# A change to a kernel

A Trainium2 kernel in raw Bass. Each change is traced through the code before it is run; then its result is given, and at the end why.

## The inputs

From the reference program:

~~~python
kernel_name = 'mk_adaln_d1_jaxref_r8_e18a4b'
~~~

The reference program's inputs, by name, type and shape:

~~~text
L0_attn_x: float32 [2, 1024, 256]
L0_attn_Wq: float32 [256, 256]
L0_attn_Wk: float32 [256, 256]
L0_attn_Wv: float32 [256, 256]
L0_attn_Wg1: float32 [256, 16]
L0_attn_Wg2: float32 [16, 256]
L0_attn_bg2: float32 [256]
L0_attn_Wgate: float32 [256, 256]
L0_attn_norm_w: float32 [16]
L0_attn_Wo: float32 [256, 256]
L0_ffn_gate_w: float32 [8, 256]
L0_ffn_expert_fc1: float32 [8, 176, 256]
L0_ffn_expert_fc2: float32 [8, 176, 256]
L0_ffn_expert_proj: float32 [8, 256, 176]
L0_ffn_shared_fc1: float32 [704, 256]
L0_ffn_shared_fc2: float32 [704, 256]
L0_ffn_shared_proj: float32 [256, 704]
L0_ffn_shared_gate_w: float32 [1, 256]
L0_c: float32 [2, 256]
L0_wmod: float32 [256, 1536]
~~~

## The kernel

This version passes the check below. Parts that the changes do not touch are left out, as marked.

~~~python
from contextlib import ExitStack
import concourse.bass as bass
from concourse import mybir
F32 = mybir.dt.float32
U32 = mybir.dt.uint32
I32 = mybir.dt.int32
ALU = mybir.AluOpType
ACT = mybir.ActivationFunctionType
AX_X = mybir.AxisListType.X
P = 128
BATCH, SEQ, HID = 2, 1024, 256
HEADS, HEAD = 16, 16
CHUNK = 64
LOWR = 16
GATE_NORM = 16.0
EPS = 1e-5
NE, TOPK, FE, FS = 8, 2, 176, 704
TOK = BATCH * SEQ
KC = HID // P
NTILE = TOK // P
BLK = 512
NBLK = TOK // BLK
BPB = SEQ // BLK
TPB = BLK // P
CPB = BLK // CHUNK
NPAIR = P // 32
FEH = FE // 2
FTS = (FS + P - 1) // P
ETILES = 40
EGRP = 8
XPAIRS = EGRP // 2
XS_ROWS = ETILES * P
NROUT = NE + 1
SCALE = HEAD ** -0.5
SH_F = [(f * P, min(P, FS - f * P)) for f in range(FTS)]
def unit_order():
    units = [("MODC", 0, 0)]
    def both(kind, blk):
        units.extend([(kind, blk, 0), (kind, blk, 1)])
    def fill(s, place):
        for part, blk, i in FILL.get((s, place), ()):
            units.extend([("SA", blk, i), ("SB", blk, i)] if part == "U" else [("SD", blk, i)])
# ... lines 43 to 89 left out
SHARED_PARTS = [(kind, blk, i) for blk in range(NBLK - 1)
                for kind, n in (("U", FTS), ("D", 2)) for i in range(n)]
FILL_PLACES = [(4, "gates", 1), (4, "half", 1), (4, "second", 1), (4, "norm", 4), (4, "stats", 2), (4, "ln", 3),
               (4, "transposed", 2), (4, "top2", 1), (4, "scatter", len(SHARED_PARTS))]
FILL = {}
# ... lines 95 to 97 left out
UNITS = unit_order()
TURN = {key: n for n, key in enumerate(UNITS)}
def free_dims(ap, dims):
    return bass.AP(ap.tensor, ap.offset, [list(ap.ap[0])] + [list(d) for d in dims])
def adaln_moe(nc, x, cT, wmod, wq, wk, wv, wg1, wg2, bg2, wgate, norm_w, wo,
              router, e_up, e_down, s_up, s_down, out):
    with ExitStack() as ctx:
        def sb(name, shape, dt=F32):
            return ctx.enter_context(nc.sbuf_tensor(name, shape, dt))
        def ps(name, shape):
            return ctx.enter_context(nc.psum_tensor(name, shape, F32))
        def sem(name):
            return ctx.enter_context(nc.semaphore(name))
        xs_dram = nc.dram_tensor("xs_sorted", (XS_ROWS, HID), F32, kind="Internal").ap()
        ys_dram = nc.dram_tensor("ys_sorted", (XS_ROWS, HID), F32, kind="Internal").ap()
        work = [ps("work0", [P, 512]), ps("work1", [P, 512])]
        at_ps = [ps(f"at_ps{j}", [P, 512]) for j in range(NPAIR)]
        o_ps = [ps("o_even", [P, 512]), ps("o_odd", [P, 512])]
        x_sb = sb("x_sb", [P, NTILE, HID])
        xn = sb("xn", [P, TPB, HID])
        xn2 = sb("xn2", [P, TPB, HID])
        h2tok = sb("h2tok", [P, NTILE, HID])
        h2T = sb("h2T", [P, 2, KC, BLK])
        hT = sb("hT", [P, KC, BLK])
        tT = sb("tT", [33, BLK])
        za = sb("za", [P, KC, BLK])
        h2T_of = [h2T[:, 0, :, :], h2T[:, 1, :, :], za[:, :, :], hT[:, :, :]]
        ktok = xn2[:, :, :].rearrange("p t (g c) -> p t g c", g=KC)
        gk = sb("gk", [P, KC, BLK])
        er_pos = sb("er_pos", [P, KC, BLK])
        er_neg = sb("er_neg", [P, KC, BLK])
        arena = sb("arena", [P, 12288])
        taken = [0]
        def part(n):
            taken[0] += n
            assert taken[0] <= 12288
            return arena[:, taken[0] - n:taken[0]]
# ... lines 135 to 166 left out
        csb = sb("csb", [P, KC, BATCH])
        csil = sb("csil", [P, KC, BATCH])
        sgn, mag = (sq[:, b, :].rearrange("p (b c) -> p b c", b=BATCH) for b in range(2))
        csil_b = sg[:, 0, 0, :].rearrange("p (k b n) -> p k b n", k=KC, b=BATCH)
        yflat = yT[:, :, :].rearrange("p k n -> p (k n)")
        onehot = yflat[:, 0:256].rearrange("p (k t e) -> p k t e", k=TOPK, t=NTILE)
        picked, dlog, posf = (yflat[:, i:i + P].rearrange("p (t e) -> p t e", t=NTILE) for i in (256, 384, 512))
        tot, incl, base = (yflat[:, i:i + P].rearrange("p (e t) -> p e t", e=NE) for i in (640, 768, 896))
        tge = sg[:, 1, 0, 0:ETILES * NE].rearrange("p (i e) -> p i e", e=NE)
        pprod = sg[:, 1, 1, 0:P].rearrange("p (t e) -> p t e", t=NTILE)
        wq_sb, wk_sb, wv_sb, wgate_sb, wo_sb = (sb(n, [P, KC, HID]) for n in
                                                ("wq_sb", "wk_sb", "wv_sb", "wgate_sb", "wo_sb"))
        wg1_sb = sb("wg1_sb", [P, KC, LOWR])
        wg2_sb = sb("wg2_sb", [33, HID])
        nw_sb = sb("nw_sb", [P, 1])
        rout_sb = sb("rout_sb", [P, KC, NROUT])
        sup_sb = sb("sup_sb", [P, KC, 2, FS])
        sdn_sb = sb("sdn_sb", [P, FTS, HID])
        ident = sb("ident", [P, P])
        tri = sb("tri", [P, P])
        ones = sb("ones", [P, P])
        bd16 = sb("bd16", [P, P])
        pmask = sb("pmask", [P, 32])
        qsel = sb("qsel", [P, 2])
        causal = sb("causal", [P, 2 * NPAIR, CHUNK])
        eps_c = sb("eps_c", [P, 1])
# ... lines 193 to 225 left out
        ld_c, ld_mod, ld_wg, ld_wgate, ld_wv, ld_wk, ld_wq, ld_wo, ld_rout, ld_sh, ld_ex = (
            sem(n) for n in ("ld_c", "ld_mod", "ld_wg", "ld_wgate", "ld_wv", "ld_wk", "ld_wq",
                             "ld_wo", "ld_rout", "ld_sh", "ld_ex"))
        xs_zero = sem("xs_zero")
        const_pool, const_dve, zero_ready = sem("const_pool"), sem("const_dve"), sem("zero_ready")
        unit_full = sem("unit_full")
        dve_step, act_step, pool_step = sem("dve_step"), sem("act_step"), sem("pool_step")
        csil_ready, csilb_ready, modc_ready, modr_ready, rows_ready = (
            sem(n) for n in ("csil_ready", "csilb_ready", "modc_ready", "modr_ready", "rows_ready"))
        ln_var, ln_rstd = [sem("ln1_var"), sem("ln2_var")], [sem("ln1_rstd"), sem("ln2_rstd")]
        xn_ready, ht_ready, tt_ready = sem("xn_ready"), sem("ht_ready"), sem("tt_ready")
# ... lines 237 to 260 left out
        comb_done, out_stored = sem("comb_done"), [sem(f"out_stored{i}") for i in range(TPB)]
        def released(key):
            kind, blk, j = key
            return {
                "MODC": [(modc_ready, 2)],
                "MODR": [(modr_ready, 2 * blk + j + 1)],
                "XT": [(ht_ready, 2 * blk + j + 1)],
                "LR": [(tt_ready, blk + 1)],
                "Z": [(zabs_done, 2 * blk + j + 1), (zmin_done, 2 * blk + j + 1)],
                "G": [(sg_ready, 2 * blk + j + 1)],
                "V": [(v_ready, 2 * blk + j + 1)],
                "K": [(kh_ready, 2 * blk + j + 1)],
                "WO": [(woev_done, 2 * blk + j + 1)],
                "Q": [(qeo_ready, 4 * blk + 2 * j + 2)],
                "KT": [(ktok_ready, 2 * blk + j + 1)],
                "KV": [(kvin_ready, 2 * blk + j + 1)],
                "HT": [(h2T_ready, 2 * blk + j + 1)],
                "RT": [(logit_ready, blk + 1)],
                "SA": [(silu_done, FTS * blk + j + 1)],
                "SB": [(hs_ready, FTS * blk + j + 1)],
                "SD": [(shev_done, 2 * blk + j + 1)],
            }[kind]
        def bank(key):
            return work[TURN[key] % 2]
        def wait_unit(eng, key):
            eng.wait_ge(unit_full, TURN[key] + 1)
        class Steps:
            def __init__(self, eng, s):
                self.eng, self.s, self.n = eng, s, 0
            def did(self, ins):
                self.n += 1
                ins.then_inc(self.s, 1)
                return self.n
            def sync(self):
                self.eng.wait_ge(self.s, self.n)
        block = ctx.enter_context(nc.Block())
        @block.sync
        def _(sp):
            sp.dma_start(x_sb[:, 0:TPB, :], x[0:BLK, :].rearrange("(t p) c -> p t c", p=P)).then_inc(ld_x[0], 16)
            sp.dma_start(csb[:, :, :], cT).then_inc(ld_c, 16)
            sp.dma_start(wmod_sb, wmod.rearrange("(k p) n -> p k n", p=P)).then_inc(ld_mod, 16)
            sp.dma_start(wg1_sb[:, :, :], wg1.rearrange("(k p) n -> p k n", p=P)).then_inc(ld_wg, 16)
            sp.wait_ge(zero_ready, 3)
            sp.dma_start(wg2_sb[0:LOWR, :], wg2).then_inc(ld_wg, 16)
            sp.dma_start(wg2_sb[32:33, :], bg2.rearrange("(a n) -> a n", a=1)).then_inc(ld_wg, 16)
            for w_sb, w, s in ((wgate_sb, wgate, ld_wgate), (wv_sb, wv, ld_wv), (wk_sb, wk, ld_wk),
                               (wq_sb, wq, ld_wq)):
                sp.dma_start(w_sb[:, :, :], w.rearrange("(k p) n -> p k n", p=P)).then_inc(s, 16)
            for i in range(1, NBLK):
                sp.dma_start(x_sb[:, i * TPB:(i + 1) * TPB, :],
                             x[i * BLK:(i + 1) * BLK, :].rearrange("(t p) c -> p t c", p=P)).then_inc(ld_x[i], 16)
            sp.dma_start(wo_sb[:, :, :], wo.rearrange("(k p) n -> p k n", p=P)).then_inc(ld_wo, 16)
            for h in range(P // HEAD):
                sp.dma_start(nw_sb[h * HEAD:(h + 1) * HEAD, :],
                             norm_w.rearrange("(p a) -> p a", a=1)).then_inc(ld_wo, 16)
            sp.dma_start(rout_sb[:, :, :], router.rearrange("(k p) n -> p k n", p=P)).then_inc(ld_rout, 16)
            sp.dma_start(sup_sb[:, :, :, :].rearrange("p k a f -> p k (a f)"),
                         s_up.rearrange("(k p) n -> p k n", p=P)).then_inc(ld_sh, 16)
            sp.dma_start(sdn_sb[:, 0:FTS - 1, :],
                         s_down[0:(FTS - 1) * P, :].rearrange("(f p) n -> p f n", p=P)).then_inc(ld_sh, 16)
            sp.dma_start(sdn_sb[0:FS - (FTS - 1) * P, FTS - 1, :], s_down[(FTS - 1) * P:FS, :]).then_inc(ld_sh, 16)
            sp.wait_ge(zero_ready, 5)
            for i in range(ETILES // 4):
                sp.dma_start(xs_dram[i * BLK:(i + 1) * BLK, :].rearrange("(t p) c -> p t c", p=P),
                             atm_zero).then_inc(xs_zero, 16)
            sp.wait_ge(set_used, 2 * NBLK)
            for e in range(NE):
                sp.dma_start(eup[:, e, :, :], e_up[e].rearrange("(k p) n -> p k n", p=P)).then_inc(ld_ex, 16)
                sp.dma_start(edn[0:FEH, e, :, :], e_down[e].rearrange("(k p) n -> p k n", p=FEH)).then_inc(ld_ex, 16)
            sp.wait_ge(xs_ready, 16 * TOPK * NTILE)
            def load_pair(q, slot):
                sp.dma_start(xt[:, slot, :, :],
                             xs_dram[bass.ds(q * (2 * P), 2 * P), :].rearrange("(t p) c -> p t c", p=P)
                             ).then_inc(ld_xt[slot], 16)
            def store_pair(q, slot):
                sp.wait_ge(y_out, q * 2 + 2)
                sp.dma_start(ys_dram[bass.ds(q * (2 * P), 2 * P), :].rearrange("(t p) c -> p t c", p=P),
                             yout[:, slot, :, :]).then_inc(ys_stored[slot], 16)
            for q in range(XPAIRS):
                load_pair(q, q)
            with sp.Fori(0, ETILES // EGRP - 1) as grp:
                for u in range(XPAIRS):
                    store_pair(grp * XPAIRS + u, u % 2)
                    sp.wait_ge(xt_full, grp * EGRP + 2 * u + 2)
                    load_pair(grp * XPAIRS + u + XPAIRS, u)
            for u in range(XPAIRS):
                store_pair(ETILES // 2 - XPAIRS + u, u % 2)
            for t in range(NTILE):
                sp.wait_ge(comb_done, t + 1)
                sp.dma_start(out[t * P:(t + 1) * P, :], fin[:, t % TPB, :]).then_inc(out_stored[t % TPB], 16)
            for s in out_stored:
                sp.wait_ge(s, 16 * (NTILE // TPB))
        @block.gpsimd
        def _(pool):
            g = nc.gpsimd
            steps = Steps(pool, pool_step)
            steps.did(g.memset(tT[:, :], 0.0))
            g.memset(wg2_sb[:, :], 0.0).then_inc(zero_ready, 1)
            steps.sync()
            pool.wait_ge(zero_ready, 1)
            g.memset(tT[32:33, :], 1.0).then_inc(zero_ready, 1)
            pool.wait_ge(zero_ready, 2)
            g.memset(eps_c[:, :], EPS).then_inc(zero_ready, 1)
            g.memset(vpad, 0.0).then_inc(zero_ready, 1)
            g.memset(atm, 0.0).then_inc(zero_ready, 1)
            steps.did(g.memset(decay[:, :, :, :], 0.0))
            steps.did(g.memset(ident[:, :], 0.0))
            for m in (ones, tri, bd16, causal):
                steps.did(g.memset(m[:, :] if m is not causal else m[:, :, :], 1.0 if m is not bd16 else 1.0 / HEAD))
            steps.did(g.memset(rowreset[:, :, :], 1.0))
            steps.did(g.memset(resets[:, :], 1.0))
            steps.sync()
            steps.did(g.affine_select(out=ident[:, :], in_=ident[:, :], compare_op=ALU.not_equal, fill=1.0,
                                      base=0, pattern=[[-1, P]], channel_multiplier=1))
            steps.did(g.affine_select(out=tri[:, :], in_=tri[:, :], compare_op=ALU.is_gt, fill=0.0,
                                      base=0, pattern=[[1, P]], channel_multiplier=-1))
            bd_v = bd16[:, :].rearrange("p (h v) -> p h v", v=HEAD)
            steps.did(g.affine_select(out=bd_v, in_=bd_v, compare_op=ALU.is_ge, fill=0.0,
                                      base=0, pattern=[[-HEAD, P // HEAD], [0, HEAD]], channel_multiplier=1))
            steps.sync()
            steps.did(g.affine_select(out=bd_v, in_=bd_v, compare_op=ALU.is_ge, fill=0.0,
                                      base=HEAD - 1, pattern=[[HEAD, P // HEAD], [0, HEAD]], channel_multiplier=-1))
            for e in range(2):
                half = causal[CHUNK * e:CHUNK * (e + 1), :, :]
                steps.sync()
                steps.did(g.affine_select(out=half, in_=half, compare_op=ALU.is_ge, fill=0.0,
                                          base=0, pattern=[[0, 2 * NPAIR], [1, CHUNK]], channel_multiplier=-1))
            steps.sync()
            steps.did(g.memset(rowreset[:, :, 0:1], 0.0))
            steps.did(g.memset(resets[:, :].rearrange("p (c l) -> p c l", l=CHUNK)[:, :, 0:1], 0.0))
            steps.did(g.iota(iota_i[:, :], [[1, ETILES]], base=0, channel_multiplier=0))
            steps.sync()
            for j in range(NPAIR):
                q = slice(32 * j, 32 * j + 32)
                steps.did(g.tensor_scalar(pmask[q, :], bd16[q, 32 * j:32 * j + 32], float(HEAD), None, ALU.mult))
                steps.sync()
            g.tensor_scalar(qsel[:, :], pmask[:, :].rearrange("p (h v) -> p h v", v=HEAD)[:, :, 0], SCALE, None,
                            ALU.mult).then_inc(const_pool, 1)
            def tokens_of_chunks(ap, e):
                return ap.rearrange("p g (t h l) -> p g t h l", t=TPB, h=2)[:, :, :, e, :]
            for s in range(NBLK + 1):
                if s >= 1:
                    b = s - 1
                    for e in range(2):
                        pool.wait_ge(rms_ready, 2 * b + e + 1)
                        if e == 0:
                            pool.wait_ge(sg_ready, 2 * b + 2)
                        m = sq[:, e, :].rearrange("p (g t l) -> p g t l", g=KC, t=TPB)
                        g.tensor_tensor(m, m, tokens_of_chunks(sg[:, b % 2, :, :], e), ALU.mult).then_inc(m_ready, 1)
                if s < NBLK:
                    for gr in range(KC):
                        pool.wait_ge(qeo_ready, 4 * s + 2 * gr + 2)
                        g.tensor_tensor(qf[:, gr, :].rearrange("p (c l) -> p c l", c=CPB), qeo[:, gr, :, 0, :],
                                        qeo[:, gr, :, 1, :], ALU.add).then_inc(qf_ready, 1)
                    pool.wait_ge(fac_ready, 2 * s + 2)
                    if s >= 1:
                        pool.wait_ge(state_ready, s)
                    k = steps.did(g.tensor_tensor(f_all[:, :, :], f_base[:, :, :], f_last[:, :, :], ALU.mult))
                    steps.sync()
# ... lines 420 to 425 left out
                    steps.sync()
                    pool.wait_ge(state_ready, s + 1)
                    first = 1 if s % BPB == 0 else 0
                    ins = g.tensor_tensor(
# ... lines 430 to 436 left out
                    ins.then_inc(tst_ready, 1)
                    pool.wait_ge(tst_ready, s + 1)
            pool.wait_ge(xs_zero, 16 * (ETILES // 4))
            pool.wait_ge(posu_ready, 1)
            pool.wait_ge(h2tok_ready, NBLK)
            for k in range(TOPK):
                for t in range(NTILE):
                    g.indirect_dma_start(out=xs_dram, out_offset=bass.IndirectOffsetOnAxis(ap=pos_u[:, k, t:t + 1], axis=0),
                                         in_=h2tok[:, t, :], in_offset=None).then_inc(xs_ready, 16)
            for s in ys_stored:
                pool.wait_ge(s, 16 * (ETILES // 4))
            for t in range(NTILE):
                if t >= 4:
                    pool.wait_ge(comb_done, t - 3)
                for k in range(TOPK):
                    g.indirect_dma_start(out=gath_sb[k][:, t % 4, :], out_offset=None, in_=ys_dram,
                                         in_offset=bass.IndirectOffsetOnAxis(ap=pos_u[:, k, t:t + 1], axis=0)
                                         ).then_inc(gath[t % 4], 16)
        def shared_act(act, a, blk):
            for f in range(FTS):
                silu_up(act, a, blk, f)
        def silu_up(act, a, blk, f):
            m = SH_F[f][1]
            if blk >= 1 and f == 0:
                wait_unit(act, ("SD", blk - 1, 1))
            wait_unit(act, ("SA", blk, f))
            a.activation(hs[0:m, f, :], bank(("SA", blk, f))[0:m, :], ACT.Silu).then_inc(silu_done, 1)
        @block.scalar
        def _(act):
# ... lines 466 to 469 left out
            def exp_ln_tables():
                a.preload_act_table_set("natural_log_exp_and_others")
            def silu_tables():
                a.preload_act_table_set("silu_and_others")
            exp_ln_tables()
            act.wait_ge(zero_ready, 3)
            def rstd_of(which, n, at):
                act.wait_ge(ln_var[which], n)
                steps.did(a.activation(lnv[:, which, :], mv[:, which, :, 1], ACT.Ln, bias=eps_c[:, 0:1]))
                steps.sync()
                a.activation(rstd[:, which, :], lnv[:, which, :], ACT.Exp, scale=-0.5).then_inc(ln_rstd[which], 1)
            rstd_of(0, 1, 0)
            def evac_mod_rows(b, h):
                wait_unit(act, ("MODR", b, h))
                a.activation(rows[:, b, 2 * h:2 * h + 2, :].rearrange("p a n -> p (a n)"),
                             bank(("MODR", b, h))[:, :], ACT.Copy).then_inc(modr_ready, 1)
            def fill(s, place):
                for kind, blk, f in FILL.get((s, place), ()):
                    if kind == "U":
                        silu_up(act, a, blk, f)
            def evac_h2T(b):
                for k in range(KC):
                    wait_unit(act, ("HT", b, k))
                    a.activation(h2T_of[b][:, k, :], bank(("HT", b, k))[:, :], ACT.Copy).then_inc(h2T_ready, 1)
            def sgate_exp(b):
                act.wait_ge(logit_ready, b + 1)
                a.activation(sgate_e[:, b * TPB:(b + 1) * TPB], logits[:, b * TPB:(b + 1) * TPB, NE], ACT.Exp,
                             scale=-1.0).then_inc(sge_ready, 1)
            def evac_v(s, jj):
                wait_unit(act, ("V", s, jj))
                for t in range(2):
                    ins = a.activation(free_dims(vpad[:, 2 * jj + t, 0, 0:1], [[64, KC * NPAIR], [48, 2], [1, HEAD]]),
                                       bank(("V", s, jj))[:, t * HID:(t + 1) * HID]
                                       .rearrange("p (r h v) -> p r h v", h=2, v=HEAD), ACT.Copy)
                ins.then_inc(v_ready, 1)
            def evac_xT(s):
                row = s // BPB
                for k in range(KC):
                    wait_unit(act, ("XT", s, k))
                    a.activation(hT[:, k, :], bank(("XT", s, k))[:, :], ACT.Identity,
                                 bias=cols[:, 0, k, row:row + 1], scale=cols[:, 1, k, row:row + 1]).then_inc(ht_ready, 1)
            def evac_low_rank(s):
                wait_unit(act, ("LR", s, 0))
                a.activation(tT[0:LOWR, :], bank(("LR", s, 0))[0:LOWR, :], ACT.Copy).then_inc(tt_ready, 1)
            def z_abs(s):
                for gr in range(KC):
                    wait_unit(act, ("Z", s, gr))
                    a.activation(za[:, gr, :], bank(("Z", s, gr))[:, :], ACT.Abs).then_inc(zabs_done, 1)
            def softplus(s):
                act.wait_ge(zabs_done, 2 * s + 2)
                steps.did(a.activation(za[:, :, :], za[:, :, :], ACT.Exp, scale=-1.0))
                steps.sync()
                a.activation(za[:, :, :], za[:, :, :], ACT.Ln, bias=1.0).then_inc(zln_done, 1)
            def gate_exps(s):
                for gr in range(KC):
                    act.wait_ge(r_ready, 2 * s + gr + 1)
# ... lines 526 to 536 left out
            def out_squares(b):
                act.wait_ge(set_used, 2 * b + 2)
                for e in range(2):
                    if b >= 1:
                        act.wait_ge(y_ready, 2 * b)
                    else:
                        act.wait_ge(rows_ready, 1)
                    a.activation(sq[:, e, :], o_ps[e][:, :], ACT.Square).then_inc(sq_ready, 1)
            def out_rms(b):
                for e in range(2):
                    act.wait_ge(ms_full, 2 * b + e + 1)
                    a.activation(sq[:, e, :], at_ps[e][:, :], ACT.Ln, bias=eps_c[:, 0:1]).then_inc(mln_done, 1)
                for e in range(2):
                    act.wait_ge(mln_done, 2 * b + e + 1)
                    a.activation(sq[:, e, :], sq[:, e, :], ACT.Exp, scale=-0.5).then_inc(rms_ready, 1)
# ... lines 552 to 559 left out
            for s in range(NBLK + 1):
# ... lines 561 to 566 left out
                if s < NBLK:
                    if s >= 2:
                        act.wait_ge(m_ready, 2 * (s - 1))
                    for gr in range(KC):
                        wait_unit(act, ("G", s, gr))
                        a.activation(sg[:, s % 2, gr, :], bank(("G", s, gr))[:, :], ACT.Silu).then_inc(sg_ready, 1)
                fill(s, "gates")
                fills = [place for place in ("half", "second") if FILL.get((s, place))]
# ... lines 575 to 578 left out
                if s < NBLK:
                    if b >= 0:
                        act.wait_ge(set_used, 2 * b + 1)
                    else:
                        act.wait_ge(zero_ready, 4)
                    evac_v(s, 0)
                fill(s, "half")
# ... lines 586 to 628 left out
            def evac_rows(i, u):
                act.wait_ge(xt_full, i + 1)
                a.activation(xT[:, u % 2, :], at_ps[u % 2][:, 0:KC * P], ACT.Copy).then_inc(xT_ready, 1)
            def expert_silu(i, u):
                act.wait_ge(up_full, i + 1)
                a.activation(esil[:, u % 2, :], at_ps[2 + u % 2][:, 0:FE], ACT.Silu).then_inc(esilu_done, 1)
            evac_rows(0, 0)
            def group(i0, last=False):
                for u in range(EGRP):
                    expert_silu(i0 + u, u)
                    if not (last and u == EGRP - 1):
                        evac_rows(i0 + u + 1, u + 1)
# ... lines 641 to 703 left out
        def _(dve):
            v = nc.vector
            steps = Steps(dve, dve_step)
            def ln_stats(which, tile0):
                for t in range(TPB):
                    steps.did(v.bn_stats(stats[:, which, t, :], x_sb[:, tile0 + t, :]))
                steps.sync()
                for t in range(TPB - 1):
                    steps.did(v.bn_aggr(mv[:, which, t, :], stats[:, which, t, :]))
                steps.sync()
                v.bn_aggr(mv[:, which, TPB - 1, :], stats[:, which, TPB - 1, :]).then_inc(ln_var[which], 1)
            def ln_rows(which, n, dst, tile0, last_sem):
                dve.wait_ge(ln_rstd[which], n)
                steps.did(v.scalar_tensor_tensor(out=nmr[:, which, :], in0=mv[:, which, :, 0], scalar=-1.0,
                                                 in1=rstd[:, which, :], op0=ALU.mult, op1=ALU.mult))
                steps.sync()
                for t in range(TPB):
                    ins = v.tensor_scalar(dst[:, t, :], x_sb[:, tile0 + t, :], rstd[:, which, t:t + 1],
                                          nmr[:, which, t:t + 1], ALU.mult, ALU.add)
                    if last_sem is not None and t == TPB - 1:
                        ins.then_inc(last_sem, 1)
                    else:
                        steps.did(ins)
# ... lines 727 to 751 left out
            def scale_wo():
                dve.wait_ge(ld_wo, 16 * 9)
                for k in range(KC):
                    steps.did(v.tensor_scalar(wo_sb[:, k, :], wo_sb[:, k, :], nw_sb[:, 0:1], None, ALU.mult))
                steps.sync()
                v.engine_nop().then_inc(rows_ready, 1)
            def mult_up(blk, f):
                m = SH_F[f][1]
                dve.wait_ge(silu_done, FTS * blk + f + 1)
                wait_unit(dve, ("SB", blk, f))
                v.tensor_tensor(hs[0:m, f, :], bank(("SB", blk, f))[0:m, :], hs[0:m, f, :], ALU.mult).then_inc(hs_ready, 1)
# ... lines 763 to 781 left out
            def fill(s, place):
                for kind, blk, i in FILL.get((s, place), ()):
                    (mult_up if kind == "U" else add_down)(blk, i)
            def evac_logits(b):
                tl = slice(b * TPB, (b + 1) * TPB)
                wait_unit(dve, ("RT", b, 0))
                v.tensor_copy(logits[:, tl, :], bank(("RT", b, 0))[:, 0:TPB * NROUT].rearrange("p (t e) -> p t e", t=TPB)
                              ).then_inc(logit_ready, 1)
            def top_two(b):
                dve.wait_ge(logit_ready, b + 1)
                for t in range(b * TPB, (b + 1) * TPB):
                    steps.did(v.max(top8[:, t, :], logits[:, t, 0:NE]))
                steps.sync()
                for t in range(b * TPB, (b + 1) * TPB):
                    steps.did(v.max_index(top8i[:, t, :], top8[:, t, :], logits[:, t, 0:NE]))
            def sgate_of(b):
                tl = slice(b * TPB, (b + 1) * TPB)
                dve.wait_ge(sge_ready, b + 1)
                steps.did(v.tensor_scalar(sgate[:, tl], sgate_e[:, tl], 1.0, None, ALU.add))
                steps.sync()
                steps.did(v.reciprocal(sgate[:, tl], sgate[:, tl]))
                steps.sync()
            def z_min(s):
                if s >= 1:
                    dve.wait_ge(pos_ready, 2 * s)
                    dve.wait_ge(fac_ready, 2 * s)
                for gr in range(KC):
                    wait_unit(dve, ("Z", s, gr))
                    dve.wait_ge(zabs_done, 2 * s + gr + 1)
                    v.tensor_scalar(gk[:, gr, :], bank(("Z", s, gr))[:, :], 0.0, None, ALU.min).then_inc(zmin_done, 1)
            def log_gate(s, gr):
                dve.wait_ge(zln_done, s + 1)
                dve.wait_ge(zmin_done, 2 * s + gr + 1)
                steps.did(v.tensor_tensor(gk[:, gr, :], gk[:, gr, :], za[:, gr, :], ALU.subtract))
                steps.sync()
                starts = gk[:, gr, :].rearrange("p (c l) -> p c l", c=CPB)[:, :, 0]
                v.tensor_copy(gbase[:, gr, :], starts).then_inc(gbase_ready, 1)
                dve.wait_ge(gbase_ready, 2 * s + gr + 1)
                steps.did(v.memset(starts, 0.0))
                steps.sync()
                v.tensor_tensor_scan(gk[:, gr, :], resets[:, :], gk[:, gr, :], 0.0,
                                     ALU.mult, ALU.add).then_inc(r_ready, 1)
            def mask_scores(n):
                if n >= 2:
                    dve.wait_ge(set_used, n - 1)
                for j in range(NPAIR):
                    dve.wait_ge(at_full, NPAIR * n + j + 1)
                    v.copy_predicated(atm[:, n % 2, j, :], causal[:, :, :].bitcast(U32).rearrange("p r l -> p (r l)"),
                                      at_ps[j][:, :]).then_inc(atm_ready, 1)
            def h2_rows(b):
                ln_rows(1, b + 1, xn2, b * TPB, None)
                steps.sync()
                ht = h2tok[:, b * TPB:(b + 1) * TPB, :]
                bc = [rows[:, b // BPB, w, :].unsqueeze(1).broadcast_to([P, TPB, HID]) for w in (CB1, SB_)]
                steps.did(v.tensor_tensor(xn2[:, :, :], xn2[:, :, :], bc[0], ALU.mult))
                steps.sync()
                v.tensor_tensor(ht, xn2[:, :, :], bc[1], ALU.add).then_inc(h2tok_ready, 1)
            def gated_out(b):
                for e in range(2):
                    dve.wait_ge(m_ready, 2 * b + e + 1)
                    ov = o_ps[e][:, :].rearrange("p (g t l) -> p g t l", g=KC, t=TPB)
                    yv = yT[:, :, :].rearrange("p g (t h l) -> p g t h l", t=TPB, h=2)[:, :, :, e, :]
                    v.tensor_tensor(yv, ov, sq[:, e, :].rearrange("p (g t l) -> p g t l", g=KC, t=TPB),
                                    ALU.mult).then_inc(y_ready, 1)
            def add_out(b):
                for jj in range(2):
                    wait_unit(dve, ("WO", b, jj))
                    steps.sync()
                    ga2 = rows[:, b // BPB, GA, :].unsqueeze(1).broadcast_to([P, 2, HID])
                    v.tensor_tensor(tmp[:, :, :], bank(("WO", b, jj))[:, :].rearrange("p (t c) -> p t c", t=2), ga2,
                                    ALU.mult).then_inc(woev_done, 1)
                    dve.wait_ge(woev_done, 2 * b + jj + 1)
                    xv = x_sb[:, b * TPB + 2 * jj:b * TPB + 2 * jj + 2, :]
                    steps.did(v.tensor_tensor(xv, xv, tmp[:, :, :], ALU.add))
                steps.sync()
# ... lines 857 to 952 left out
            def expert_h(i, u):
                dve.wait_ge(esilu_done, i + 1)
                v.tensor_tensor(esil[:, u % 2, :], at_ps[2 + u % 2][:, FE:2 * FE], esil[:, u % 2, :],
                                ALU.mult).then_inc(h_ready, 1)
            def evac_hT(i, u):
                dve.wait_ge(hTp_full, i + 1)
                v.tensor_copy(hTe[0:FEH, u % 2, :], o_ps[u % 2][0:FEH, 0:2 * P]).then_inc(hTe_ready, 1)
            def evac_y(i, u):
                dve.wait_ge(down_full, i + 1)
                v.tensor_copy(yout[:, (u // 2) % 2, u % 2, :], work[u % 2][:, 0:HID]).then_inc(y_out, 1)
            def y_slot_free(i0, u):
                n = 16 * (u // 4)
                if not isinstance(i0, int) or i0 or n:
                    dve.wait_ge(ys_stored[(u // 2) % 2], i0 * 4 + n)
# ... lines 967 to 1010 left out
            for jj in range(2):
# ... lines 1012 to 1016 left out
                add_down(NBLK - 1, jj, into=fin[:, 2 * jj:2 * jj + 2, :])
        def shared_up(pe, t_, begin, blk, f):
            if blk == 0 and f == 0:
                pe.wait_ge(ld_sh, 48)
            f0, m = SH_F[f]
            for kind, w in (("SA", 0), ("SB", 1)):
                o = begin((kind, blk, f))
                for k in range(KC):
                    ins = t_.matmul(o[0:m, :], sup_sb[:, k, w, f0:f0 + m], h2T_of[blk][:, k, :],
                                    start=(k == 0), stop=(k == KC - 1))
                ins.then_inc(unit_full, 1)
        def shared_down(pe, t_, begin, blk, jj):
            pe.wait_ge(hs_ready, FTS * (blk + 1))
            o = begin(("SD", blk, jj))
            for t in range(2):
                tk = slice((2 * jj + t) * P, (2 * jj + t + 1) * P)
                for f, (_, m) in enumerate(SH_F):
                    ins = t_.matmul(o[:, t * HID:(t + 1) * HID], hs[0:m, f, tk], sdn_sb[0:m, f, :],
                                    start=(f == 0), stop=(f == FTS - 1))
            ins.then_inc(unit_full, 1)
        @block.tensor
        def _(pe):
            t_ = nc.tensor
            def begin(key):
                n = TURN[key]
                if n >= 2:
                    for s, val in released(UNITS[n - 2]):
                        pe.wait_ge(s, val)
                return bank(key)
            def project(key, w, gr, rhs, rows_=P):
                o = begin(key)
                for k in range(KC):
                    ins = t_.matmul(o[0:rows_, :], w[:, k, gr * P:gr * P + rows_], rhs[:, k, :],
                                    start=(k == 0), stop=(k == KC - 1))
                ins.then_inc(unit_full, 1)
            pe.wait_ge(csil_ready, 1)
            pe.wait_ge(ld_mod, 16)
            o = begin(("MODC", 0, 0))
            for w in range(2):
                for h in range(KC):
                    for k in range(KC):
                        c0 = w * HID + h * P
                        ins = t_.matmul(o[:, (w * KC + h) * BATCH:(w * KC + h + 1) * BATCH], wmod_sb[:, k, c0:c0 + P],
                                        csil[:, k, :], start=(k == 0), stop=(k == KC - 1))
            ins.then_inc(unit_full, 1)
            pe.wait_ge(csilb_ready, 1)
            def mod_rows(b, h):
                o = begin(("MODR", b, h))
                for k in range(KC):
                    ins = t_.matmul(o[:, :], csil_b[:, k, b, :], wmod_sb[:, k, (h + 1) * 512:(h + 2) * 512],
                                    start=(k == 0), stop=(k == KC - 1))
                ins.then_inc(unit_full, 1)
            pe.wait_ge(const_pool, 1)
            def score(n, q, j):
                tl, gr = q // KC, q % KC
                r = slice(32 * j, 32 * j + 32)
                for e in range(2):
                    c = 4 * (n % 2) + 2 * tl + e
                    ins = t_.matmul(at_ps[j][CHUNK * e:CHUNK * (e + 1), q * P:(q + 1) * P],
                                    kh[r, gr, c * CHUNK:(c + 1) * CHUNK],
                                    qeo[r, gr, c, :, :].rearrange("p h l -> p (h l)"), start=True, stop=True)
                if q == 2 * KC - 1:
                    ins.then_inc(at_full, 1)
            def scores_first(b):
                for q in range(2 * KC):
                    for j in range(NPAIR):
                        if b >= 1 and q == 0:
                            pe.wait_ge(atm_ready, NPAIR * (2 * b - 1) + j + 1)
                        score(2 * b, q, j)
            def scores_second(b):
                for j in range(NPAIR):
                    pe.wait_ge(atm_ready, NPAIR * 2 * b + j + 1)
                    for q in range(2 * KC):
                        score(2 * b + 1, q, j)
            def o_reg(gr, t):
                return slice((gr * TPB + t) * CHUNK, (gr * TPB + t + 1) * CHUNK)
# ... lines 1093 to 1105 left out
            def from_chunk(b, n):
                pe.wait_ge(atm_ready, NPAIR * (n + 1))
                for tl in range(2):
                    t = 2 * (n % 2) + tl
# ... lines 1110 to 1120 left out
            def fill(s, place):
                for kind, blk, i in FILL.get((s, place), ()):
                    (shared_up if kind == "U" else shared_down)(pe, t_, begin, blk, i)
            def transpose_h2(b):
                pe.wait_ge(h2tok_ready, b + 1)
                for k in range(KC):
                    o = begin(("HT", b, k))
                    for t in range(TPB):
                        ins = t_.transpose(o[:, t * P:(t + 1) * P], h2tok[:, b * TPB + t, k * P:(k + 1) * P], ident[:, :])
                    ins.then_inc(unit_full, 1)
            def router(b):
                pe.wait_ge(h2T_ready, 2 * b + 2)
                o = begin(("RT", b, 0))
                for t in range(TPB):
                    for k in range(KC):
                        ins = t_.matmul(o[:, t * NROUT:(t + 1) * NROUT], h2T_of[b][:, k, t * P:(t + 1) * P], rout_sb[:, k, :],
                                        start=(k == 0), stop=(k == KC - 1))
                ins.then_inc(unit_full, 1)
            def values(s, jj):
                o = begin(("V", s, jj))
                for t in range(2):
                    tk = slice((2 * jj + t) * P, (2 * jj + t + 1) * P)
                    for k in range(KC):
                        ins = t_.matmul(o[:, t * HID:(t + 1) * HID], hT[:, k, tk], wv_sb[:, k, :],
                                        start=(k == 0), stop=(k == KC - 1))
                ins.then_inc(unit_full, 1)
            def transpose_x(s):
                pe.wait_ge(xn_ready, s + 1)
                for k in range(KC):
                    o = begin(("XT", s, k))
                    for t in range(TPB):
                        ins = t_.transpose(o[:, t * P:(t + 1) * P], xn[:, t, k * P:(k + 1) * P], ident[:, :])
                    ins.then_inc(unit_full, 1)
            def low_rank(s):
                pe.wait_ge(ht_ready, 2 * s + 2)
                project(("LR", s, 0), wg1_sb, 0, hT, LOWR)
            def gate_logits(s):
                pe.wait_ge(tt_ready, s + 1)
                for gr in range(KC):
                    o = begin(("Z", s, gr))
                    t_.matmul(o[:, :], wg2_sb[:, gr * P:(gr + 1) * P], tT[:, :], start=True, stop=True).then_inc(unit_full, 1)
            def mean_squares(b):
                for e in range(2):
                    pe.wait_ge(sq_ready, 2 * b + e + 1)
                    t_.matmul(at_ps[e][:, :], bd16[:, :], sq[:, e, :], start=True, stop=True).then_inc(ms_full, 1)
            def key_rows(s):
                for gr in range(KC):
                    o = begin(("KT", s, gr))
                    pe.wait_ge(kh_ready, 2 * s + gr + 1)
                    for t in range(TPB):
                        ins = t_.transpose(o[:, t * P:(t + 1) * P], kh[:, gr, t * P:(t + 1) * P], ident[:, :])
                    ins.then_inc(unit_full, 1)
            def project_out(b, jj):
                if b == 0:
                    pe.wait_ge(rows_ready, 1)
                pe.wait_ge(y_ready, 2 * b + 2)
                o = begin(("WO", b, jj))
                for t in range(2):
                    tk = slice((2 * jj + t) * P, (2 * jj + t + 1) * P)
                    for k in range(KC):
                        ins = t_.matmul(o[:, t * HID:(t + 1) * HID], yT[:, k, tk], wo_sb[:, k, :],
                                        start=(k == 0), stop=(k == KC - 1))
                ins.then_inc(unit_full, 1)
            def key_values(s):
                pe.wait_ge(ktok_ready, 2 * s + 2)
                pe.wait_ge(v_ready, 2 * s + 2)
                for e in range(2):
                    o = begin(("KV", s, e))
                    ks = slice(CHUNK * e, CHUNK * (e + 1))
                    for gr in range(KC):
                        for t in range(TPB):
                            reg = slice((gr * TPB + t) * 32, (gr * TPB + t + 1) * 32)
                            for j in range(NPAIR):
                                r = slice(32 * j, 32 * j + 32)
                                ins = t_.matmul(o[r, reg], ktok[ks, t, gr, r],
                                                free_dims(vpad[ks, t, gr * NPAIR + j, 0:1], [[48, 2], [1, HEAD]]),
                                                start=True, stop=True)
                    ins.then_inc(unit_full, 1)
            transpose_x(0)
            mod_rows(0, 0)
            pe.wait_ge(ld_wg, 48)
            low_rank(0)
            mod_rows(0, 1)
            gate_logits(0)
            mod_rows(1, 0)
            mod_rows(1, 1)
            for s in range(NBLK + 1):
                b, h = s - 1, s - 2
                if b >= 0:
                    pe.wait_ge(kh_ready, 2 * b + 2)
                    pe.wait_ge(qeo_ready, 4 * b + 4)
                    if b >= 1:
                        pe.wait_ge(mln_done, 2 * b)
# ... lines 1214 to 1277 left out
            t_.matmul(at_ps[2][:, 0:P], tri[:, :], pv, start=True, stop=True)
            t_.matmul(at_ps[2][:, P:2 * P], ones[:, :], pv, start=True, stop=True).then_inc(rank_full, 1)
            fill(NBLK, "scatter")
            def rows_T(i, u):
                if u % 2 == 0:
                    pe.wait_ge(ld_xt[u // 2], 16 * (i // EGRP + 1) if isinstance(i, int) else i0_loads(i, u))
                at_least(pe, xT_ready, i, -1)
                for k in range(KC):
                    ins = t_.transpose(at_ps[u % 2][:, k * P:(k + 1) * P], xt[:, u // 2, u % 2, k * P:(k + 1) * P],
                                       ident[:, :])
                ins.then_inc(xt_full, 1)
            def i0_loads(i, u):
                return (i - u) * (16 // EGRP) + 16
            def at_least(eng, s, i, d):
                if not isinstance(i, int) or i + d > 0:
                    eng.wait_ge(s, i + d)
            def up(i, u, e):
                pe.wait_ge(xT_ready, i + 1)
                at_least(pe, h_ready, i, -1)
                for k in range(KC):
                    ins = t_.matmul(at_ps[2 + u % 2][:, 0:2 * FE], xT[:, u % 2, k * P:(k + 1) * P],
                                    eup[:, bass.ds(e, 1), k, :].rearrange("p a n -> p (a n)"), start=(k == 0), stop=(k == KC - 1))
                ins.then_inc(up_full, 1)
            def hid_T(i, u):
                pe.wait_ge(h_ready, i + 1)
                at_least(pe, hTe_ready, i, -1)
                for k in range(2):
                    ins = t_.transpose(o_ps[u % 2][0:FEH, k * P:(k + 1) * P], esil[:, u % 2, k * FEH:(k + 1) * FEH], ident[:, :])
                ins.then_inc(hTp_full, 1)
            def down(i, u, e):
                pe.wait_ge(hTe_ready, i + 1)
                at_least(pe, y_out, i, -1)
                for k in range(2):
                    ins = t_.matmul(work[u % 2][:, 0:HID], hTe[0:FEH, u % 2, k * P:(k + 1) * P],
                                    edn[0:FEH, bass.ds(e, 1), k, :].rearrange("p a n -> p (a n)"), start=(k == 0), stop=(k == 1))
                ins.then_inc(down_full, 1)
            ereg = [pe.alloc_register(f"expert{u}") for u in range(EGRP)]
            def fetch_experts(i0):
                pe.load(ereg, texp_u[0:1, bass.ds(i0, EGRP)])
# ... lines 1317 to 1334 left out
            def rows_T_next(i0):
                rows_T(i0 + EGRP, 0)
            def previous():
                return [pe.snap(r, min_val=0, max_val=NE - 1) for r in eprev]
# ... lines 1339 to 1357 left out
def kernel(**inputs):
# ... lines 1359 to 1377 left out
    for name, a in arrays.items():
        a = np.ascontiguousarray(a)
        data[f"in_{name}"] = a
        args[name] = nc.dram_tensor(f"in_{name}", a.shape, mybir.dt.from_np(a.dtype), kind="ExternalInput").ap()
    out = nc.dram_tensor("out_rows", (TOK, HID), F32, kind="ExternalOutput").ap()
# ... lines 1383 to 1386 left out
~~~

## The check

Each version is built for the chip and then run in the instruction-level simulator with its race detector on. The run must end, and the outputs must be finite and agree with the reference within bounds. A version can fail by a data race, a semaphore race, a deadlock, NaN or inf, wrong values, a read of memory that it has not written, or a refusal by the build. The simulator fills memory that was never written with NaN and refuses most reads of bytes that still belong to an earlier tile. The race detector takes semaphore waits and drains, with what follows from them, as order. Queue order serves between TensorE's matmuls and transposes, except in the row-tile case below; on another engine it does not order a compute instruction's write after an earlier compute instruction's read, whatever the distance. It also counts as data races, when nothing orders them, two engines on one PSUM bank and 32-partition quadrant, reads included; two matmuls from different row tiles of one tiling mode into one bank and quadrant; and two Pool instructions in which different Q7 cores both read or both write the same 16 partitions, the cores being counted from each operand's start partition. A wait on an engine's compute instruction covers its earlier compute instructions. Most reads of SBUF or PSUM bytes last written under another tensor's name are refused, padding included.

## Change 1, to the kernel above

~~~diff
--- before.py
+++ after.py
@@ -119,7 +119,8 @@
         h2tok = sb("h2tok", [P, NTILE, HID])
         h2T = sb("h2T", [P, 2, KC, BLK])
         hT = sb("hT", [P, KC, BLK])
-        tT = sb("tT", [33, BLK])
+        tT = sb("tT", [P, BLK // 2])
+        lr_bias = sb("lr_bias", [P, 1])
         za = sb("za", [P, KC, BLK])
         h2T_of = [h2T[:, 0, :, :], h2T[:, 1, :, :], za[:, :, :], hT[:, :, :]]
         ktok = xn2[:, :, :].rearrange("p t (g c) -> p t g c", g=KC)
@@ -176,8 +177,8 @@
         pprod = sg[:, 1, 1, 0:P].rearrange("p (t e) -> p t e", t=NTILE)
         wq_sb, wk_sb, wv_sb, wgate_sb, wo_sb = (sb(n, [P, KC, HID]) for n in
                                                 ("wq_sb", "wk_sb", "wv_sb", "wgate_sb", "wo_sb"))
-        wg1_sb = sb("wg1_sb", [P, KC, LOWR])
-        wg2_sb = sb("wg2_sb", [33, HID])
+        wg1_sb = sb("wg1_sb", [P, KC, 32])
+        wg2_sb = sb("wg2_sb", [P, HID])
         nw_sb = sb("nw_sb", [P, 1])
         rout_sb = sb("rout_sb", [P, KC, NROUT])
         sup_sb = sb("sup_sb", [P, KC, 2, FS])
@@ -299,10 +300,13 @@
             sp.dma_start(x_sb[:, 0:TPB, :], x[0:BLK, :].rearrange("(t p) c -> p t c", p=P)).then_inc(ld_x[0], 16)
             sp.dma_start(csb[:, :, :], cT).then_inc(ld_c, 16)
             sp.dma_start(wmod_sb, wmod.rearrange("(k p) n -> p k n", p=P)).then_inc(ld_mod, 16)
-            sp.dma_start(wg1_sb[:, :, :], wg1.rearrange("(k p) n -> p k n", p=P)).then_inc(ld_wg, 16)
             sp.wait_ge(zero_ready, 3)
-            sp.dma_start(wg2_sb[0:LOWR, :], wg2).then_inc(ld_wg, 16)
-            sp.dma_start(wg2_sb[32:33, :], bg2.rearrange("(a n) -> a n", a=1)).then_inc(ld_wg, 16)
+            sp.dma_start(wg1_sb[:, :, 0:LOWR], wg1.rearrange("(k p) n -> p k n", p=P)).then_inc(ld_wg, 16)
+            for j in range(NPAIR):
+                sp.dma_start(wg2_sb[32 * j:32 * j + LOWR, :], wg2).then_inc(ld_wg, 16)
+            for j in range(0, NPAIR, 2):
+                sp.dma_start(wg2_sb[32 * j + LOWR:32 * j + LOWR + 1, :], bg2.rearrange("(a n) -> a n", a=1)
+                             ).then_inc(ld_wg, 16)
             for w_sb, w, s in ((wgate_sb, wgate, ld_wgate), (wv_sb, wv, ld_wv), (wk_sb, wk, ld_wk),
                                (wq_sb, wq, ld_wq)):
                 sp.dma_start(w_sb[:, :, :], w.rearrange("(k p) n -> p k n", p=P)).then_inc(s, 16)
@@ -354,12 +358,9 @@
         def _(pool):
             g = nc.gpsimd
             steps = Steps(pool, pool_step)
-            steps.did(g.memset(tT[:, :], 0.0))
+            g.memset(wg1_sb[:, :, :], 0.0).then_inc(zero_ready, 1)
             g.memset(wg2_sb[:, :], 0.0).then_inc(zero_ready, 1)
-            steps.sync()
-            pool.wait_ge(zero_ready, 1)
-            g.memset(tT[32:33, :], 1.0).then_inc(zero_ready, 1)
-            pool.wait_ge(zero_ready, 2)
+            steps.did(g.memset(lr_bias[:, :], 0.0))
             g.memset(eps_c[:, :], EPS).then_inc(zero_ready, 1)
             g.memset(vpad, 0.0).then_inc(zero_ready, 1)
             g.memset(atm, 0.0).then_inc(zero_ready, 1)
@@ -385,6 +386,10 @@
                 steps.sync()
                 steps.did(g.affine_select(out=half, in_=half, compare_op=ALU.is_ge, fill=0.0,
                                           base=0, pattern=[[0, 2 * NPAIR], [1, CHUNK]], channel_multiplier=-1))
+            for j in range(0, NPAIR, 2):
+                steps.sync()
+                steps.did(g.affine_select(out=lr_bias[:, :], in_=lr_bias[:, :], compare_op=ALU.not_equal, fill=1.0,
+                                          base=-(32 * j + LOWR), pattern=[[0, 1]], channel_multiplier=1))
             steps.sync()
             steps.did(g.memset(rowreset[:, :, 0:1], 0.0))
             steps.did(g.memset(resets[:, :].rearrange("p (c l) -> p c l", l=CHUNK)[:, :, 0:1], 0.0))
@@ -510,7 +515,10 @@
                                  bias=cols[:, 0, k, row:row + 1], scale=cols[:, 1, k, row:row + 1]).then_inc(ht_ready, 1)
             def evac_low_rank(s):
                 wait_unit(act, ("LR", s, 0))
-                a.activation(tT[0:LOWR, :], bank(("LR", s, 0))[0:LOWR, :], ACT.Copy).then_inc(tt_ready, 1)
+                if s == 0:
+                    act.wait_ge(const_pool, 1)
+                a.activation(tT[:, :], bank(("LR", s, 0))[:, 0:BLK // 2], ACT.Identity,
+                             bias=lr_bias[:, 0:1]).then_inc(tt_ready, 1)
             def z_abs(s):
                 for gr in range(KC):
                     wait_unit(act, ("Z", s, gr))
@@ -1043,10 +1051,10 @@
                     for s, val in released(UNITS[n - 2]):
                         pe.wait_ge(s, val)
                 return bank(key)
-            def project(key, w, gr, rhs, rows_=P):
+            def project(key, w, gr, rhs):
                 o = begin(key)
                 for k in range(KC):
-                    ins = t_.matmul(o[0:rows_, :], w[:, k, gr * P:gr * P + rows_], rhs[:, k, :],
+                    ins = t_.matmul(o[:, :], w[:, k, gr * P:(gr + 1) * P], rhs[:, k, :],
                                     start=(k == 0), stop=(k == KC - 1))
                 ins.then_inc(unit_full, 1)
             pe.wait_ge(csil_ready, 1)
@@ -1153,12 +1161,24 @@
                     ins.then_inc(unit_full, 1)
             def low_rank(s):
                 pe.wait_ge(ht_ready, 2 * s + 2)
-                project(("LR", s, 0), wg1_sb, 0, hT, LOWR)
+                o = begin(("LR", s, 0))
+                for half in range(2):
+                    for k in range(KC):
+                        r = slice(32 * (2 * half + k), 32 * (2 * half + k) + 32)
+                        ins = t_.matmul(o[r, 0:BLK // 2], wg1_sb[:, k, :], hT[:, k, half * (BLK // 2):(half + 1) * (BLK // 2)],
+                                        start=True, stop=True)
+                ins.then_inc(unit_full, 1)
             def gate_logits(s):
                 pe.wait_ge(tt_ready, s + 1)
-                for gr in range(KC):
-                    o = begin(("Z", s, gr))
-                    t_.matmul(o[:, :], wg2_sb[:, gr * P:(gr + 1) * P], tT[:, :], start=True, stop=True).then_inc(unit_full, 1)
+                o = [begin(("Z", s, gr)) for gr in range(KC)]
+                for turn in range(2):
+                    for gr in range(KC):
+                        half = (gr + turn) % 2
+                        r = slice(2 * 32 * half, 2 * 32 * half + 64)
+                        ins = t_.matmul(o[gr][:, half * (BLK // 2):(half + 1) * (BLK // 2)], wg2_sb[r, gr * P:(gr + 1) * P],
+                                        tT[r, :], start=True, stop=True)
+                        if turn:
+                            ins.then_inc(unit_full, 1)
             def mean_squares(b):
                 for e in range(2):
                     pe.wait_ge(sq_ready, 2 * b + e + 1)
@@ -1198,7 +1218,7 @@
                     ins.then_inc(unit_full, 1)
             transpose_x(0)
             mod_rows(0, 0)
-            pe.wait_ge(ld_wg, 48)
+            pe.wait_ge(ld_wg, 16 * (NPAIR + 3))
             low_rank(0)
             mod_rows(0, 1)
             gate_logits(0)
~~~

### Trace

1. Hunks in order.
 - `tT` goes from [33, 512] to [128, 256]; `lr_bias` [128, 1] is new.
 - `wg1_sb` widens from 16 to 32 columns, and `wg2_sb` goes from 33 to 128 partitions.
 - sync: the `wg1` load moves behind `zero_ready` 3 and writes columns 0:16. Four `wg2` copies and two `bg2` rows follow on `ld_wg`.
 - gpsimd: both `tT` memsets go, with one `steps.sync()` and the waits on `zero_ready` 1 and 2. Memsets of `wg1_sb` (increments `zero_ready`) and `lr_bias` (steps) come in.
 - gpsimd: two `affine_select` on `lr_bias`.
 - scalar: `evac_low_rank` waits for `const_pool`, reads 128 partitions by 256 columns and adds a bias.
 - `project` loses `rows_`.
 - tensor: `low_rank` issues four 32-column matmuls; `gate_logits` issues four 64-row matmuls over two banks; the `ld_wg` threshold is 16 * (NPAIR + 3).

2. Space. Per partition `tT` falls from 2048 to 1024 bytes, `wg1_sb` rises from 128 to 256, `wg2_sb` stays at 1024, and `lr_bias` adds 4 plus padding. The total shrinks, so nothing is at risk here.

3. Does `zero_ready` still mean what its waiters need? The increments are now `wg1_sb` (1), `wg2_sb` (2), `eps_c` (3), `vpad` (4), `atm` (5). The sync engine waits for 3 before it writes `wg1_sb` and `wg2_sb`, so both memsets are complete. The scalar engine waits for 3 for `eps_c` and 4 for `vpad`, and sync waits for 5 for `atm_zero`. All of these match. The removed waits guarded the overlapping `tT` writes, which no longer exist.

4. `ld_wg` count. One `wg1` load, four `wg2` loads and two `bg2` loads make 7 DMAs, or 112. The wait is 16 * (4 + 3) = 112, the full total. Destinations: rows 0-15, 32-47, 64-79, 96-111, then rows 16 and 80. They are disjoint, so no two loads touch the same bytes. The remaining rows hold zeros from the memset.

5. `lr_bias`. The value tested is p - 16 for j = 0 and p - 80 for j = 2. Where it is not zero the input is kept, otherwise 1.0 is filled, so partitions 16 and 80 become 1. Each `affine_select` follows a `steps.sync()`, which orders it after the memset and after the other one. Another `steps.sync()` follows before the `qsel` instruction that increments `const_pool`. Does the scalar wait `act.wait_ge(const_pool, 1)` cover the bias, and can it block for ever? It covers the bias, because Pool passed that sync first. Pool's constant section waits only on its own semaphores, so no cycle appears.

6. `low_rank`. For half 0, k = 0 the output is o[0:32, 0:256]; half 0, k = 1 gives o[32:64]; half 1 gives o[64:96] and o[96:128]. Each contracts all 128 partitions with 32 stationary columns. Do four `start=True` in one bank disturb one another? The Trainium skill (PSUM page) states that the clear covers the bank on the quadrants written, and each output owns one quadrant. These are column tiles over the same rows, which may share a bank at different partitions. Columns 16:32 of `wg1_sb` are zero, so output rows 16-31 of every strip are written zeros. The evacuation reads all 128 partitions of 256 columns, and every one is written.

7. Values in `gate_logits`. For half 0 the contraction runs over rows 0-63: partial k = 0 times `wg2`, row 16 as 1 times `bg2`, and partial k = 1 times `wg2` in rows 32-47. Other rows are zero on both sides. Half 1 is the same over rows 64-127 with row 80. The sum equals the former product, with the bias once. Output columns 0:256 and 256:512 match the two halves of the block.

8. Start conditions. `o = [begin(...) for gr in range(KC)]` now waits for the predecessors of both units before any matmul. For s = 0 the second wait concerns the unit two places before Z1. Z1 needed that wait before as well, and `z_abs` needs Z1, so the release must come without `z_abs` finishing. `unit_full` increments once for gr = 0 and once for gr = 1, both in turn 1, so the counts stay in `TURN` order. A wait on turn 1's gr = 0 instruction covers both halves of its bank.

9. Which row tile writes which bank? Run by hand:
 - turn 0, gr 0: half 0, rows 0-63, bank Z0, columns 0:256.
 - turn 0, gr 1: half 1, rows 64-127, bank Z1, columns 256:512.
 - turn 1, gr 0: half 1, rows 64-127, bank Z0, columns 256:512.
 - turn 1, gr 1: half 0, rows 0-63, bank Z1, columns 0:256.
 Adjacent instructions of one turn hit different banks. Across turns, however, bank Z0 is written first from row tile 0 and then from row tile 64, each over all 128 output partitions and hence all four quadrants. Both have the same tiling mode, 64 rows by 128 columns.

10. Is anything ordering turn 0's gr 0 before turn 1's gr 0? Between them stands only the turn 0 matmul for gr 1. No `wait_ge` stands inside the loops, and turn 0 matmuls increment nothing, since `then_inc` sits under `if turn:`. Queue order ties turn 1's gr 0 to turn 0's gr 1, which share rows 64-127, but turn 0's gr 0 is on other rows and queue order does not serve across row tiles. The chain through gr 1 therefore breaks at its first link. Disjoint columns do not help: the Trainium skill (PSUM page) says two TensorE writes from different row tiles into one bank and quadrant raise a collision, and that software must synchronise them. Bank Z1 has the mirrored pair, rows 64-127 and then 0-63. The pattern repeats for every s that calls `gate_logits`, starting with `gate_logits(0)`.

11. Does printed neighbouring code share a bank between row tiles in this way? `score` gives each 32-row strip j its own `at_ps[j]`, and `key_values` takes a separate `begin` for each 64-row e. The new code alone mixes them.

12. Remaining reuse. `tT` is rewritten after the next LR unit's `unit_full`, which covers the earlier `gate_logits` reads. That closes.

13. Weighing. Arithmetic, counts, initialisation and the bias path all hold. The fault is the pair in step 10, present on every schedule because no semaphore lies between the two turns. The forecast is a data race in `gate_logits(0)`: a PSUM bank written from two row tiles without order.

Verdict before the run: it fails with a data race (chance of passing: 6 in 100).

### Result

The version failed with a data race.

~~~text
PsumBankConflict: PSUM bank conflict (core 0): PE WRITE(work0) and the earlier PE WRITE(work0) both use PSUM bank 0, partitions 0-31, and nothing orders them: the earlier instruction is PE instruction #25 and engine PE is only synchronized with PE instructions through #24. PSUM collision: two Tensor Engine matmuls from different row tiles (stationary operands at SBUF partitions 0 and 64, tiling mode 64x128) write the same PSUM bank quadrant (partitions 0-127 and 0-127) without ordering. The PE array runs different row tiles of one tiling mode concurrently; on trn2 this is NRT error 1004 (PSUM_COLLISION) at 4 or more fp32 columns per matmul and silently wrong sums at 1-2 columns.
Prior Instruction I-2155 :  PE Matmult wait:S[modr_ready]>=2 out=[dt.float32@work0_set:[[512, 128], [1, 256]]] in=[dt.float32@tT_set:[[256, 64], [1, 256]], dt.float32@wg2_sb_set:[[256, 64], [1, 128]]] start_tensor_calc=True stop_tensor_calc=True tile_size=(64, 128) tile_position=(0, 0) 
Current Instruction I-2157 :  PE Matmult out=[dt.float32@work0_set+256:[[512, 128], [1, 256]]] in=[dt.float32@tT_set+16384:[[256, 64], [1, 256]], dt.float32@wg2_sb_set+16384:[[256, 64], [1, 128]]] start_tensor_calc=True stop_tensor_calc=True tile_size=(64, 128) tile_position=(64, 0)  update:S[unit_full]++1
~~~

## Trying a fix

Step 10 found it: I-2155 (tile position (0, 0), wait modr_ready>=2) and I-2157 (position (64, 0), work0_set+256) are bank Z0's two halves, unordered past instruction #24. One PE wait on both turn-0 matmuls before turn 1 cures this and Z1's mirrored pair.

~~~diff
--- before.py
+++ after.py
@@ -236,4 +236,5 @@
         ln_var, ln_rstd = [sem("ln1_var"), sem("ln2_var")], [sem("ln1_rstd"), sem("ln2_rstd")]
         xn_ready, ht_ready, tt_ready = sem("xn_ready"), sem("ht_ready"), sem("tt_ready")
+        z_half = sem("z_half")
         zabs_done, zmin_done, zln_done = sem("zabs_done"), sem("zmin_done"), sem("zln_done")
         r_ready, gbase_ready = sem("r_ready"), sem("gbase_ready")
@@ -1173,4 +1174,6 @@
                 o = [begin(("Z", s, gr)) for gr in range(KC)]
                 for turn in range(2):
+                    if turn:
+                        pe.wait_ge(z_half, KC * (s + 1))
                     for gr in range(KC):
                         half = (gr + turn) % 2
@@ -1178,6 +1181,5 @@
                         ins = t_.matmul(o[gr][:, half * (BLK // 2):(half + 1) * (BLK // 2)], wg2_sb[r, gr * P:(gr + 1) * P],
                                         tT[r, :], start=True, stop=True)
-                        if turn:
-                            ins.then_inc(unit_full, 1)
+                        ins.then_inc(unit_full if turn else z_half, 1)
             def mean_squares(b):
                 for e in range(2):
~~~

Each call adds KC increments to z_half in turn 0, and turn 1 waits for KC * (s + 1), so both banks' first writes are complete before the second row tile writes. The next call's increments follow that wait, and unit_full keeps its count. Remaining risks are the call order of gate_logits, likely once per s, room for one more semaphore, and a fault hidden later, such as the earlier begin of Z1 on later blocks. Chance of passing: 86 in 100.

The patched version passed the check.

The run confirms that one wait on both turn 0 matmuls removes the conflict and that the new semaphore still builds; the patched version was not run on a chip. It cures the fault and gives up the overlap between the two turns, while the two matmuls within a turn stay unordered in different banks. The threshold `KC * (s + 1)` rests on a guess at left-out calls of `gate_logits`, one per `s` in rising order, which the pass bears out.

## Why change 1 failed

The deciding rule comes from the check and the Trainium skill (PSUM page): queue order does not protect a bank and quadrant between row tiles of one mode. Before the change `gate_logits` wrote each bank with one matmul from one row position. The PSUM page gives error 1004 at four or more columns; here there are 256. The tensor page has matmuls start and end in program order, but that does not keep matmuls of different row tiles from running at the same time; whether this pair, with a matmul between, would overlap on a chip is unsettled.

The trace in hindsight. Steps 9 and 10 decided it: the hand run names the very pair that the check refused, with only one matmul between the two writes.

Step 8 closes on "`z_abs` needs Z1, so the release must come without `z_abs` finishing". That holds for `z_abs` as a whole but does not rule out a deadlock: its gr 0 part waits only for Z0, so a release could hang on that part, and Z0 now comes after the second `begin`. The step needed the left-out `unit_order`. The patched version keeps both `begin` calls first, so its pass settles that doubt for the checker; for s = 0 the printed wait, `modr_ready` at 2, is the release of MODR (0, 1).

Step 11's "The new code alone mixes them" rests partly on left-out lines, `from_chunk` among them. No second fault was named, and none showed.

Step 3 says that the removed waits guarded the overlapping `tT` writes. The `steps.sync()` and the wait on `zero_ready` 1 stood before the second `tT` memset, but the wait on `zero_ready` 2 stood after it and ordered no overlapping `tT` write. The patched version lacks these waits too, so the slip does not touch the verdict.

To carry over. When a contraction is split into row tiles, list for each PSUM bank and quadrant the row position of every matmul that writes it; two positions of one tiling mode need a wait that covers the earlier matmul, or an explicit drain, between them, even with disjoint columns and another matmul in between.
